# A change to a kernel

A Trainium2 kernel in raw Bass for eight cores. Each change is traced through the code before it is run; then its result is given, and at the end why.

## The inputs

From the reference program:

~~~python
kernel_name = 'mk_hybrid_d1_jaxref_r4_1393a5'
~~~

The reference program's inputs, by name, type and shape, before any split over the cores:

~~~text
L0_attn_a_hidden_states: float32 [16, 1024, 256]
L0_attn_a_Wq: float32 [256, 256]
L0_attn_a_bq: float32 [256]
L0_attn_a_Wk: float32 [256, 256]
L0_attn_a_bk: float32 [256]
L0_attn_a_Wv: float32 [256, 256]
L0_attn_a_bv: float32 [256]
L0_attn_a_Wo: float32 [256, 256]
L0_attn_a_bo: float32 [256]
L0_attn_a_gru_const: float32 [1, 16, 1, 1]
L0_attn_a_gru_W: float32 [8, 16]
L0_attn_a_gru_b: float32 [8]
L0_attn_a_rel_embed: float32 [80, 16]
L0_attn_b_Wqa: float32 [256, 64]
L0_attn_b_Wqb: float32 [64, 256]
L0_attn_b_Wkva: float32 [256, 32]
L0_attn_b_Wkvb: float32 [32, 128]
L0_attn_b_Wout: float32 [256, 256]
L0_attn_b_bout: float32 [256]
L0_ffn_rhs: float32 [256, 256]
~~~

## The kernel

This version passes the check below. Parts that the changes do not touch are left out, as marked.

~~~python
from contextlib import ExitStack
import numpy as np
import concourse.bass as bass
from concourse import mybir
ALU = mybir.AluOpType
ACT = mybir.ActivationFunctionType
F32 = mybir.dt.float32
BF16 = mybir.dt.bfloat16
AX_X = mybir.AxisListType.X
CORES = 8
P = 128
N = 1024
# ... lines 13 to 152 left out
def wait_past(eng, sem, value):
    if value > 0:
        eng.wait_ge(sem, value)
def front_a(nc, a, ident, identb, eps, qw, rs, tabs, tabsb, skew, far_rows, rs_row, gall, q1, k1, kd1, g1, gate1, vt, B, shared,
# ... lines 157 to 162 left out
    def wait_parts_stored(eng, b):
        for j in range(QK):
            eng.wait_ge(s_qk_out[j], 16 * (b + 1))
        for m in range(KE):
            eng.wait_ge(s_kd_out[m], 16 * (b + 1))
    def wait_gates_stored(eng, b):
        eng.wait_ge(s_g_out, G_OUTS * 16 * (b + 1))
    def wait_stored(eng, b):
        wait_parts_stored(eng, b)
        wait_gates_stored(eng, b)
# ... lines 173 to 184 left out
        def sem(name):
            return nc.alloc_semaphore("fa_" + name)
# ... lines 187 to 635 left out
                        for t in range(VG):
                            at = (half * VG + t) * P
                            for k in range(KE):
                                i = pe.matmul(vg[half][:, t, 0:E + 2 * H], hT[:, k, at:at + P], wvg[:, k, :],
                                              start=(k == 0), stop=(k == KE - 1))
                        i.then_inc(s_v, 1)
                def project_qk(b, j):
                    pe.wait_ge(s_vt, 2 * b + 1)
                    wait_past(pe, s_ev, QK * b + j - 1)
                    w, m = j // KE, j % KE
                    for c in range(2):
                        for k in range(KE):
                            i = pe.matmul(qp[:, j % 2, c * BANK:(c + 1) * BANK], wqk[:, w, k, m * P:(m + 1) * P],
                                          hT[:, k, c * BANK:(c + 1) * BANK], start=(k == 0), stop=(k == KE - 1))
                    i.then_inc(s_qk, 1)
                def turn_weights():
                    pe.wait_ge(s_w, W_QUANT)
                    pe.wait_ge(s_vt, 2)
                    for k in range(KE):
                        for t in range(KE):
                            i = pe.transpose(wt_ps[:, k, t * P:(t + 1) * P], wquant[:, t, k * P:(k + 1) * P], identb[:])
                    i.then_inc(s_wt, 1)
                def turn_gates(b):
                    pe.wait_ge(s_gp, GATE * (b + 1))
                    pe.wait_ge(s_vt, 2 * (b + 1))
                    for t in range(NT):
                        pe.transpose(gate_tp[:, t * P // BANK, t * P % BANK:t * P % BANK + P], z[:, 3, t, :], ident[:])
                        i = pe.transpose(gtp[0:3 * H, t * P:(t + 1) * P], gs[:, t].rearrange("p s h -> p (s h)"), identb[:])
                    i.then_inc(s_gt, 1)
                table_rows()
                pe.wait_ge(w_in, 16 * W_LOADS)
                for b in range(B):
                    turn_h(b)
                    project_v_gates(b)
                    project_qk(b, 0)
                    project_qk(b, 1)
                    if b == 0:
                        turn_weights()
                    project_qk(b, 2)
                    turn_gates(b)
                    project_qk(b, 3)
    return Front(load_tables, wait_parts_stored, wait_stored)
def attend(nc, tag, B, life, ident, identb, q, k, values, o, inverse, shared, early, pending, far=None, selectors=None):
    causal = far is None
    KG = 1 if causal else G
    K0 = SH_ROW + 3
    KT = K0 if causal else K_FAR
    with ExitStack() as ctx:
        def sb(name, shape, dt):
            return ctx.enter_context(nc.sbuf_tensor(tag + name, shape, dt))
        def sem(name):
            return ctx.enter_context(nc.semaphore(tag + name))
        prob = sb("prob", [P, 2, G, N], F32)
        QA = [early[0] if n == 0 else sb(f"QA{n}", [K0 if causal else K_ODD, G, N], BF16) for n in range(SETS)]
        KA = [early[1] if n == 0 else sb(f"KA{n}", [KT, KG, N], BF16) for n in range(SETS)]
        if not causal:
            DA = [early[3] if n == 0 else sb(f"DA{n}", [P, G, N // 2], BF16) for n in range(SETS)]
            above = sb("above", [P, 2, N // 2], F32)
        OS, rows01, maskb = shared.out, shared.rows01, shared.maskb
        mx = sb("mx", [P, 2, G, NT], F32)
        mrest = sb("mrest", [P, G * NT], F32)
        mparts = sb("mparts", [P, 3, G * NT], BF16)
        mT = sb("mT", [3 * G * NT, P], BF16)
        ROW = G * N // P
        den, iden, iparts = shared.den, shared.iden, shared.iparts
        if not causal:
            kd, g1, gate, far_rows, gall, tabs, tabsb, (bf16_tables_in, f32_tables_in) = far
            table_landed = 16 * P // STRIP
            gates = sb("gates", [P, G, N], F32)
            near = sb("near", [P, 2, NEAR], F32)
            DGB = shared.item[:].rearrange("p k n -> p (k n)").bitcast(BF16).rearrange("p (t g c) -> p t g c", t=NT, g=G)
        sc = ctx.enter_context(nc.psum_tensor(tag + "sc", [P, 2, N], F32))
        mp = ctx.enter_context(nc.psum_tensor(tag + "mp", [P, 2, BANK], F32))
        op = ctx.enter_context(nc.psum_tensor(tag + "op", [P, N], F32))
        mtp = mp[:, 1, :].bitcast(BF16)
        s_set = sem("prepared")
        s_ones = sem("ones")
        s_select_in = None if causal else sem("selectors_in")
        s_select = None if causal else sem("selectors_bf16")
        s_masked = sem("later_keys_cleared") if causal else None
# ... lines 716 to 721 stand in the diff
        s_exp = sem("exp_done")
        PV_0 = 2
        s_pv = sem("key_block_summed")
        s_max_mm = sem("max_scores_ready")
        MAX_0 = 2
        s_max = sem("max_done")
        s_m = sem("max_parts")
        M_STEPS = 5 if causal else 4
        s_mt = sem("max_transposed")
        s_mT = sem("max_copied")
        s_sh = [sem(f"shift_in{n}") for n in range(SETS)]
        OS_0 = 1
        s_os = life.enter_context(nc.semaphore(tag + "out_copied"))
        O_0 = G * 16
        s_o = life.enter_context(nc.semaphore(tag + "out_stored"))
        DEN_0 = 16
        s_den = life.enter_context(nc.semaphore(tag + "sums_in"))
        s_item = life.enter_context(nc.semaphore(tag + "first_item_in"))
        s_inv = life.enter_context(nc.semaphore(tag + "inverse_steps"))
        I_0 = 3 * 16
        s_i = life.enter_context(nc.semaphore(tag + "inverses_stored"))
        PROD_0 = 1
        s_prod = None if causal else sem("near_products")
        NEAR_0 = 2
        s_near = None if causal else sem("near_added")
        s_gates = [None if causal else sem(f"gates_in{n}") for n in range(2)]
        s_dgb = None if causal else sem("gate_diagonals_bf16")
        FIRST_BANKS = 8
        loads = 13 if causal else 18
        early_loads = loads + (1 if causal else 2)
        last = B * HG
        todo_s = score_units(causal)
        todo_m = max_units() if causal else [(i, (g,), 0, N) for i in range(NT) for g in range(G)]
        SU, MU = len(todo_s), len(todo_m)
        assert MU % 2 == 0 and SU % 2 == 0
        through = [sum(u[0] <= j for u in todo_s) for j in range(NT)]
        max_through = [sum(u[0] <= i for u in todo_m) for i in range(NT)]
        steps = []
        for u, (j, heads, _) in enumerate(todo_s):
            of_block = through[j] - (through[j - 1] if j > 0 else 0)
            share = u - (through[j] - of_block)
            lo = P * (j - 1) if causal else 0
            at = [lo + (N - lo) // P * part // of_block * P for part in (share, share + 1)]
            steps.append((u, j - 1, *at) if j > 0 else (u, None, 0, 0))
        tail = P * (NT - 1) if causal else 0
        quarter = max(P, (N - tail) // 4)
        steps += [(None, NT - 1, lo, lo + quarter) for lo in range(tail, N, quarter)]
        width = [(len(todo_s[u][1]) * (N - todo_s[u][2]) if u is not None else 0) + 4 * (hi - lo)
                 for u, _, lo, hi in steps]
        max_width = [len(u[1]) * (u[3] - u[2]) + 64 for u in todo_m]
        done = [sum(width[:i + 1]) / sum(width) for i in range(len(steps))]
        max_done = [sum(max_width[:m]) / sum(max_width) for m in range(MU)]
        TURN_AT = max(i for i in range(len(steps)) if done[i] <= 1 - LEAD[causal])
        behind = range(TURN_AT + 2, len(steps))
        EARLY = sum(m < 1 - done[TURN_AT + 1] for m in max_done)
        plan = [[] for _ in steps]
        for m in range(MU):
            if m < EARLY:
                plan[behind[m * len(behind) // EARLY]].append((2, m))
            else:
                share = (max_done[m] - max_done[EARLY]) / (1 - max_done[EARLY]) * done[TURN_AT]
                plan[next(i for i in range(len(steps)) if done[i] > share)].append((1, m))
        def planned(i, b, hg):
            units = []
            for ahead, m in plan[i]:
                if not (isinstance(b, int) and b * HG + hg + ahead >= last):
                    nb, nh = following(b, hg) if ahead == 1 else following(*following(b, hg))
                    units.append((b * HG + hg + ahead, nb, nh, m))
            return units
        def visit(eng, turn):
            if B > 1:
                for b in range(B - 1):
                    for hg in range(HG):
                        turn(b, hg, False)
            for hg in range(HG):
                turn(B - 1, hg, hg == HG - 1)
        def score_view(u, heads, lo):
            w = N - lo
            if len(heads) == 1:
                return sc[:, u % 2, lo:].unsqueeze(1)
# ... lines 802 to 807 left out
        def pair_banks(n, u):
            at = u % 4 if n == 0 else 0
            both = mp if at == 0 else (op[:] if at == 3 else sc[:, at - 1]).rearrange("p (k c) -> p k c", k=2)
            return both[:, 0], both[:, 1]
# ... lines 812 to 817 left out
        def invert(vec, n, step):
# ... lines 819 to 822 left out
            elif step == 1:
                vec.wait_ge(s_inv, 5 * n + 1)
                vec.tensor_copy(iparts[:, 0], iden[:, 0]).then_inc(s_inv, 1)
            elif step == 2:
                vec.wait_ge(s_inv, 5 * n + 2)
                vec.tensor_tensor(iden[:, 1], iden[:, 0], iparts[:, 0], ALU.subtract).then_inc(s_inv, 1)
            elif step == 3:
                vec.wait_ge(s_inv, 5 * n + 3)
                vec.tensor_copy(iparts[:, 1], iden[:, 1]).then_inc(s_inv, 1)
            elif step == 4:
# ... lines 833 to 857 left out
        with nc.Block() as block:
            @block.sync
            def _(sp):
# ... lines 861 to 892 left out
                for s, start in ((s_exp, EXP_0), (s_pv, PV_0), (s_max, MAX_0), (s_os, OS_0), (s_o, O_0),
# ... lines 894 to 917 left out
                def turn(b, hg, final):
                    n = b * HG + hg
                    if not causal:
                        sp.wait_ge(s_prod, PROD_0 + SU * n)
                        load_gates(b, hg, 1)
                    if not (isinstance(b, int) and b == B - 1 and hg >= HG - 2):
                        b2, h2 = following(*following(b, hg))
                        if (b2, h2) == (B - 1, 0):
                            if causal:
                                pending.wait_stored(sp)
                            else:
                                pending.wait_stored(sp, B - 1)
                        if n > 0:
                            sp.wait_ge(s_pv, PV_0 + NT * n)
                        load(b2, h2)
                    store_inverse(sp, n)
                    if not causal and not final:
                        sp.wait_ge(s_prod, PROD_0 + SU * n + through[max(j for j in range(NT) if near_columns(j)[0] < BANK)])
                        load_gates(*following(b, hg), 0)
                    if not final:
                        shift(n + 1)
                    if n == last - 2:
                        sp.wait_ge(s_o, O_0 + G * 16 * HG)
                        sp.wait_ge(s_i, I_0 + 3 * 16 * (HG + 1))
                        sp.dma_start(shared.inv_sums, inverse[1].rearrange("q r n -> (q r) n")).then_inc(s_item, 16)
                        sp.dma_start(shared.item[:], o[0].rearrange("(k p) n -> p k n", p=P)).then_inc(s_item, 16)
                    if not final:
                        store_group(sp, b, hg)
                visit(sp, turn)
            @block.gpsimd
            def _(pool):
                def clear_later_keys(b, hg, final):
                    n = b * HG + hg
                    for j in range(NT):
                        pool.wait_ge(s_exp, EXP_0 + SU * n + through[j])
                        own = prob[:, j % 2, :, j * P:(j + 1) * P]
                        pool.affine_select(out=own, in_=own, pattern=[[0, G], [1, P]], compare_op=ALU.is_ge, fill=0.0,
                                           base=0, channel_multiplier=-1).then_inc(s_masked, 1)
                def diagonals(b, hg, t):
                    gate = gall[:, b, t, hg * G:(hg + 1) * G].unsqueeze(2).to_broadcast([P, G, P])
                    pool.tensor_tensor(DGB[:, t], ident[:].unsqueeze(1).to_broadcast([P, G, P]), gate,
                                       ALU.mult).then_inc(s_dgb, 1)
                def turn(b, hg, final):
                    n = b * HG + hg
                    after_next = None
                    if not (isinstance(b, int) and b == B - 1 and hg >= HG - 2):
                        after_next = following(*following(b, hg))
                    if b == 0:
                        pool.wait_ge(f32_tables_in[hg], table_landed)
                    for u, (j, (g,), _) in enumerate(todo_s):
                        lo, hi, place = near_columns(j)
                        if u == 0:
                            pool.wait_ge(s_gates[0], 16 * (n + 1))
                        if g == 0 and hi > BANK and near_columns(j - 1)[1] <= BANK:
                            pool.wait_ge(s_gates[1], 16 * (n + 1))
                        pool.wait_ge(s_near, NEAR_0 + SU * n + u - 1)
                        pool.tensor_tensor(near[:, u % 2, 0:hi - lo], gates[:, g, lo:hi], tabs[:, hg * G + g, place],
                                           ALU.mult).then_inc(s_prod, 1)
                        if g == G - 1 and j > 0 and after_next:
                            pool.wait_ge(s_max, MAX_0 + MU * (n + 1) + max_through[j - 1])
                            diagonals(*after_next, j - 1)
                    if after_next:
                        pool.wait_ge(s_max, MAX_0 + MU * (n + 1) + max_through[NT - 1])
                        diagonals(*after_next, NT - 1)
                if causal:
                    visit(pool, clear_later_keys)
                else:
                    for t in range(NT):
                        diagonals(0, 0, t)
                    for t in range(NT):
                        pool.wait_ge(s_max, MAX_0 + max_through[t])
                        diagonals(*following(0, 0), t)
                    visit(pool, turn)
            @block.scalar
            def _(act):
                def copy_out(n):
                    act.wait_ge(s_pv, PV_0 + NT * (n + 1))
                    act.wait_ge(s_o, O_0 + G * 16 * n)
                    act.wait_ge(s_den, DEN_0 + 16 * n)
                    if n == 0 and not causal:
# ... lines 998 to 1003 stand in the diff
                def odd_after(n, u):
                    if u == 0:
                        odd_above(n, 0)
                    if u + 1 < MU:
                        odd_above(n, u + 1)
                def turn(b, hg, final):
                    n = b * HG + hg
                    for i, (u, *_) in enumerate(steps):
                        maxima = [] if causal else planned(i, b, hg)
                        for m in maxima[:2]:
                            odd_after(m[0], m[3])
                        if u is not None:
                            j, heads, lo = todo_s[u]
                            if causal:
                                act.wait_ge(s_scores, SU * n + u + 1)
                            else:
                                act.wait_ge(s_near, NEAR_0 + SU * n + u + 1)
                            act.wait_ge(s_pv, PV_0 + NT * n + j - 1)
                            act.activation(prob[:, j % 2, heads[0]:heads[-1] + 1, lo:], score_view(u, heads, lo),
                                           ACT.Exp).then_inc(s_exp, 1)
                        for m in maxima[2:]:
                            odd_after(m[0], m[3])
                    copy_out(n)
                if not causal:
                    for u in range(MU):
                        odd_after(0, u)
                    for u in range(EARLY):
                        odd_after(1, u)
                    pending.wait_parts_stored(act, B - 1)
                visit(act, turn)
            @block.vector
            def _(vec):
                def max_unit(n, u):
# ... lines 1037 to 1043 stand in the diff
                        return
                    vec.reduce_max(mx[:, lo // BANK, heads[0]:heads[-1] + 1, i],
                                   max_bank(n, u)[:, 0:len(heads) * (hi - lo)].rearrange("p (g c) -> p g c", g=len(heads)),
                                   AX_X).then_inc(s_max, 1)
                def shift_parts(n):
                    flat = mx[:, 0].rearrange("p g i -> p (g i)")
                    vec.wait_ge(s_max, MAX_0 + MU * (n + 1))
                    if causal:
                        vec.tensor_tensor(mx[:, 0, :, NT // 2:], mx[:, 0, :, NT // 2:], mx[:, 1, :, NT // 2:],
                                          ALU.max).then_inc(s_m, 1)
                        vec.wait_ge(s_m, M_STEPS * n + 1)
                    if not isinstance(n, int) or n > 0:
                        vec.wait_ge(s_mT, n)
                    vec.tensor_scalar(mparts[:, 0], flat, -1.0, None, ALU.mult).then_inc(s_m, 1)
                    vec.wait_ge(s_m, M_STEPS * (n + 1) - 3)
                    vec.scalar_tensor_tensor(out=mrest[:], in0=flat, scalar=-1.0, in1=mparts[:, 0],
                                             op0=ALU.mult, op1=ALU.subtract).then_inc(s_m, 1)
                    vec.wait_ge(s_m, M_STEPS * (n + 1) - 2)
                    vec.tensor_copy(mparts[:, 1], mrest[:]).then_inc(s_m, 1)
                    vec.wait_ge(s_m, M_STEPS * (n + 1) - 1)
                    vec.tensor_tensor(mparts[:, 2], mrest[:], mparts[:, 1], ALU.subtract).then_inc(s_m, 1)
                def copy_turned(n):
                    vec.wait_ge(s_mt, n + 1)
                    vec.tensor_copy(mT[:], mtp[0:3 * G * NT, 0:P]).then_inc(s_mT, 1)
                if not causal:
                    for n in range(1, SETS):
                        vec.memset(DA[n][SH_ROW:], 0.0).then_inc(s_zero, 1)
                vec.memset(den[:], 1.0).then_inc(s_ones, 1)
                vec.wait_ge(s_ones, 1)
                for u in range(MU):
                    max_unit(0, u)
                shift_parts(0)
                copy_turned(0)
                if not causal:
                    vec.wait_ge(s_select_in, 32)
                    vec.tensor_copy(shared.iselb[:].rearrange("r k p -> r (k p)"), OS[0:3 * H, 0:KE * P]).then_inc(s_select, 1)
                    vec.tensor_copy(maskb[:], OS[:, KE * P:(KE + 1) * P]).then_inc(s_select, 1)
                for u in range(EARLY):
                    max_unit(1, u)
                def add_near(n, u):
                    lo, hi, _ = near_columns(todo_s[u][0])
                    vec.wait_ge(s_scores, SU * n + u + 1)
                    vec.wait_ge(s_prod, PROD_0 + SU * n + u + 1)
                    vec.tensor_tensor(sc[:, u % 2, lo:hi], sc[:, u % 2, lo:hi], near[:, u % 2, 0:hi - lo],
                                      ALU.add).then_inc(s_near, 1)
                def turn(b, hg, final):
                    n = b * HG + hg
                    for i, (u, *_) in enumerate(steps):
                        maxima = planned(i, b, hg)
                        if len(maxima) > 1:
                            m = maxima.pop(0)
                            max_unit(m[0], m[3])
                        if not causal and u is not None:
                            add_near(n, u)
                        for m in maxima:
                            max_unit(m[0], m[3])
                        invert(vec, n, i - SU // 2)
                        if not final and i == TURN_AT:
                            shift_parts(n + 1)
                        if not final and i == TURN_AT + 1:
                            vec.wait_ge(s_sh[n % SETS], 48 * (n // SETS + 1))
                            copy_turned(n + 1)
                visit(vec, turn)
            @block.tensor
            def _(pe):
                def pieces(pairs):
                    seen, cuts = set(), []
                    for lo, hi, how in pairs:
                        for c0, c1 in cut([], lo, hi):
                            cuts.append((c0, c1, how, c0 // BANK not in seen))
                            seen.add(c0 // BANK)
                    return cuts
                def scores(n, hg, u):
                    at = n % SETS
                    j, heads, first = todo_s[u]
                    keys = slice(j * P, (j + 1) * P)
                    pe.wait_ge(s_exp, EXP_0 + SU * n + u - 1)
                    if causal:
                        for g in heads:
                            base, opens = 0, True
                            if len(heads) > 1:
                                per_bank = len(heads) // 2
                                base = g % len(heads) // per_bank * BANK + g % per_bank * (N - first) - first
                                opens = g % per_bank == 0
                            for c0, c1 in cut([], base + first, base + N):
                                i = pe.matmul(sc[:, u % 2, c0:c1], KA[at][0:K0, 0, keys],
                                              QA[at][0:K0, g, c0 - base:c1 - base], start=opens, stop=True,
                                              skip_group_check=True)
                    else:
                        g = heads[0]
                        split = near_columns(j)[0]
                        todo = [(0, split, K_FAR), (split, N, K_NEAR)]
                        for c0, c1, rows, opens in pieces(todo):
                            i = pe.matmul(sc[:, u % 2, c0:c1], KA[at][0:rows, g, keys], QA[at][0:rows, g, c0:c1],
                                          start=opens, stop=True, skip_group_check=True)
                    i.then_inc(s_scores, 1)
                def bias(bank, i, g, hg, odd):
                    c0, c1 = max(0, P * i - BEFORE), min(N, P * (i + 1) + BEFORE)
                    at = c0 - P * i + BEFORE
                    head = hg * G + g
                    x = pe.matmul(bank[:, c0 // 2:c1 // 2], DGB[:, i, g, :], tabsb[:, head, at + odd:at + c1 - c0:2],
                                  start=False, stop=True, skip_group_check=True)
                    if c1 < N and not odd:
                        x = pe.matmul(bank[:, c1 // 2:], DGB[:, i, g, :],
                                      tabsb[:, head, NEAR:NEAR + 1].to_broadcast([P, (N - c1) // 2]),
                                      start=False, stop=True, skip_group_check=True)
                    return x
                def differences(n, u):
# ... lines 1152 to 1161 stand in the diff
                def pair_scores(n, hg, u):
                    i, (g,), *_ = todo_m[u]
                    if u == 0:
                        if n < HG:
                            pe.wait_ge(bf16_tables_in[hg], table_landed)
                        if n > 0:
                            pe.wait_ge(s_mT, n)
                        differences(n, 0)
                        bias(pair_banks(n, 0)[1], i, g, hg, 1).then_inc(s_diff, 1)
                    if n == 0:
                        wait_past(pe, s_max, MAX_0 + u - 3)
                    else:
                        pe.wait_ge(s_max, MAX_0 + MU * n + u)
                    at = n % SETS
                    even = pair_banks(n, u)[0]
                    pe.matmul(even, QA[at][0:EVEN_ROWS, g, i * P:(i + 1) * P], KA[at][0:EVEN_ROWS, g, 0::2],
                              start=True, stop=True, skip_group_check=True)
                    if u + 1 < MU:
                        differences(n, u + 1)
                    bias(even, i, g, hg, 0).then_inc(s_max_mm, 1)
                    if u + 1 < MU:
                        i, (g,), *_ = todo_m[u + 1]
                        bias(pair_banks(n, u + 1)[1], i, g, hg, 1).then_inc(s_diff, 1)
                def max_scores(n, hg, u):
                    if not causal:
                        pair_scores(n, hg, u)
                        return
                    at = n % SETS
                    i, heads, lo, hi = todo_m[u]
                    bank = max_bank(n, u)
                    pe.wait_ge(s_max, MAX_0 + MU * n + max(u - (FIRST_BANKS if n == 0 else 2) + 1, 1 - MAX_0))
                    if u in (0, 1) and n == 1:
                        pe.wait_ge(s_mT, 1)
                    elif u == 1 and (not isinstance(n, int) or n > 0):
                        pe.wait_ge(s_mT, n)
                    for g in heads:
                        base = (g - heads[0]) * (hi - lo) - lo
                        x = pe.matmul(bank[:, base + lo:base + hi], QA[at][0:K0, g, i * P:(i + 1) * P],
                                      KA[at][0:K0, 0, lo:hi], start=(g == heads[0]), stop=True, skip_group_check=True)
                        if hi == (i + 1) * P:
                            x = pe.matmul(bank[:, base + hi - P:base + hi], identb[:], maskb[:], start=False,
                                          stop=True, skip_group_check=True)
                    x.then_inc(s_max_mm, 1)
                def turn_maxima(n):
                    pe.wait_ge(s_m, M_STEPS * (n + 1))
                    pe.transpose(mtp[0:3 * G * NT, 0:P], mparts[:].rearrange("p s m -> p (s m)"), identb[:]).then_inc(s_mt, 1)
                pe.wait_ge(early[2], 16 * early_loads)
                for u in range(MU):
                    max_scores(0, 0, u)
                turn_maxima(0)
                pe.wait_ge(s_set, 16 * (SETS - 1) * (1 if causal else 2))
                pe.wait_ge(s_ld[1], 16 * loads)
                for u in range(EARLY):
                    max_scores(1, 1, u)
                def sums(n, b, hg, j, lo, hi):
                    if causal:
                        pe.wait_ge(s_masked, NT * n + j + 1)
                    else:
                        pe.wait_ge(s_exp, EXP_0 + SU * n + through[j])
                    if j == 0 and lo == 0:
                        pe.wait_ge(s_os, OS_0 + n)
                    for g in range(G):
                        head = hg if causal else hg * G + g
                        for c0, c1 in cut([], lo, hi):
                            x = pe.matmul(op[VW * g:VW * g + VS, c0:c1], values[:, b, j, head, :],
                                          prob[:, j % 2, g, c0:c1], start=(j == 0 and c0 % BANK == 0),
                                          stop=(j == NT - 1), tile_position=(0, VW * g), skip_group_check=True)
                    if hi == N:
                        x.then_inc(s_pv, 1)
                def turn(b, hg, final):
                    n = b * HG + hg
                    pe.wait_ge(s_sh[n % SETS], 48 * (n // SETS + 1))
                    for i, (u, j, lo, hi) in enumerate(steps):
                        maxima = planned(i, b, hg)
                        if maxima and maxima[0][3] == 0:
                            coming = maxima[0][0]
                            early_one = 1 if coming % SETS == 0 else 0
                            pe.wait_ge(s_ld[coming % SETS], 16 * loads * (coming // SETS + 1 - early_one))
                        if len(maxima) > 1:
                            m = maxima.pop(0)
# ... lines 1242 to 1260 left out
        def sem(name):
            return ctx.enter_context(nc.semaphore(tag + name))
# ... lines 1263 to 1792 left out
~~~

## The check

Each version is built for the chip and then run in the instruction-level simulator with its race detector on. The run must end, and the outputs must be finite and agree with the reference within bounds. A version can fail by a data race, a semaphore race, a deadlock, NaN or inf, wrong values, a read of memory that it has not written, or a refusal by the build. The simulator fills memory that was never written with NaN and refuses most reads of bytes that still belong to an earlier tile.

## Change 1, to the kernel above

~~~diff
--- before.py
+++ after.py
@@ -716,6 +716,15 @@
         s_zero = None if causal else sem("difference_rows_cleared")
         s_diff = None if causal else sem("odd_less_even_ready")
         s_above = None if causal else sem("odd_above_even")
+        s_above_dve = None if causal else sem("odd_above_even_by_vector")
+        OWN = 4
+        def above_by_vector(u):
+            return u % OWN == OWN - 1
+        def wait_above(eng, unit):
+            if above_by_vector(unit):
+                wait_past(eng, s_above_dve, (unit + 1) // OWN)
+            else:
+                wait_past(eng, s_above, unit + 1 - (unit + 1) // OWN)
         s_ld = [sem(f"group_in{n}") for n in range(SETS)]
         s_scores = sem("scores_ready")
         EXP_0 = 2
@@ -998,6 +1007,8 @@
                         act.wait_ge(s_select, 2)
                     act.activation(OS[:], op[:], ACT.Copy).then_inc(s_os, 1)
                 def odd_above(n, u):
+                    if above_by_vector(u):
+                        return
                     act.wait_ge(s_diff, MU * n + u + 1)
                     act.wait_ge(s_max, MAX_0 + MU * n + u - 1)
                     act.activation(above[:, u % 2], pair_banks(n, u)[1], ACT.Relu).then_inc(s_above, 1)
@@ -1037,7 +1048,12 @@
                     i, heads, lo, hi = todo_m[u]
                     vec.wait_ge(s_max_mm, MU * n + u + 1)
                     if not causal:
-                        vec.wait_ge(s_above, MU * n + u + 1)
+                        if above_by_vector(u):
+                            vec.wait_ge(s_diff, MU * n + u + 1)
+                            vec.wait_ge(s_max, MAX_0 + MU * n + u - 1)
+                            vec.tensor_scalar(above[:, u % 2], pair_banks(n, u)[1], 0.0, None,
+                                              ALU.max).then_inc(s_above_dve, 1)
+                        wait_above(vec, MU * n + u)
                         vec.tensor_tensor_reduce(out=above[:, u % 2], in0=pair_banks(n, u)[0], in1=above[:, u % 2],
                                                  scale=1.0, scalar=LOWEST, op0=ALU.add, op1=ALU.max,
                                                  accum_out=mx[:, 0, heads[0], i:i + 1]).then_inc(s_max, 1)
@@ -1152,10 +1168,10 @@
                     i, (g,), *_ = todo_m[u]
                     if u % G == 0:
                         pe.wait_ge(s_dgb, NT * n + i + 1)
-                    if n == 0:
-                        wait_past(pe, s_above, u - 3)
-                    else:
-                        pe.wait_ge(s_above, MU * n + u)
+                    if n > 0:
+                        wait_above(pe, MU * n + u - 1)
+                    elif u > 3:
+                        wait_above(pe, u - 4)
                     at = n % SETS
                     pe.matmul(pair_banks(n, u)[1], QA[at][EVEN_ROWS:K_ODD, g, i * P:(i + 1) * P],
                               DA[at][EVEN_ROWS:K_ODD, g, :], start=True, stop=True, skip_group_check=True)
~~~

### Trace

1. Hunks in order.
   - Hunk 1 adds semaphore `s_above_dve`, `OWN = 4`, the predicate `above_by_vector(u)` (true for u = 3, 7, 11, ...), and `wait_above`, which picks one of two semaphores and a count.
   - Hunk 2 makes ACT's `odd_above` return for those units. The read of `pair_banks(n, u)[1]`, the write of `above[:, u % 2]` and the `s_above` increment go with it.
   - Hunk 3, in DVE's `max_unit`, adds waits on `s_diff` and `s_max` and a `tensor_scalar` max with 0.0 from `pair_banks(n, u)[1]` into `above[:, u % 2]`. It increments `s_above_dve`, and `wait_above` then stands before the reduce.
   - Hunk 4, in PE's `differences`, replaces the waits on `s_above` by `wait_above(pe, MU * n + u - 1)` for n > 0 and `wait_above(pe, u - 4)` for n == 0 with u > 3.

2. Counts. Far from causal, `todo_m` has NT * G units. `N` is 1024 and `P` is 128, so with blocks of P rows NT is 8 and MU is a multiple of 8. Therefore `(MU * n + u) % 4 == u % 4`, and the predicate gives the same answer on a unit within a group and on a global unit. For global unit 3, the DVE count is (3+1)//4 = 1, the first DVE increment. For global unit 4, the ACT count is 5 - 1 = 4, since units 0, 1, 2 and 4 have incremented. For unit 7 the DVE count is 2. For the last unit MU-1 it is MU/4. The arithmetic closes in every case.

3. Is the new operand legal? `vec.tensor_scalar(above[:, u % 2], pair_banks(n, u)[1], 0.0, None, ALU.max)` has one PSUM input, an immediate and an F32 SBUF output. The Trainium skill's PSUM page lets VectorE read PSUM and limits an instruction to one PSUM tensor input, so this form is within the rule. `max(x, 0)` equals Relu for finite x.

4. Is the same-engine read-after-write on `above` ordered? The reduce reads `above[:, u % 2]` that the preceding DVE instruction wrote. The Trainium skill's Vector engine page warns that the drain is no visibility fence. `wait_above(vec, MU * n + u)` waits for `s_above_dve` at (unit+1)//4, which is exactly the increment of that `tensor_scalar`. It is ordered.

5. Is the slot of `above` free before the new write? At n = 0, u = 3 the slot is 1, last read by the reduce of unit 1. `vec.wait_ge(s_max, MAX_0 + MU * n + u - 1)` asks for 2 + 2 = 4; beyond the start value 2, that is two reduces done, units 0 and 1. The next ACT write to slot 1, unit 5, waits for 2 + 4 = 6, so units 0 to 3 are reduced. Both directions hold.

6. n = 0 on the PE. `pair_banks(0, u)` rotates over four pairs. `differences(0, 4)` reuses pair 0 and waits for unit 0, done by ACT: `s_above` >= 1. `differences(0, 7)` reuses pair 3 and waits for unit 3, done by DVE: `s_above_dve` >= 1. Can DVE reach unit 3 by then? `differences(0, 7)` is issued inside `pair_scores(0, 0, 6)`. By then PE has issued `bias(even, ...).then_inc(s_max_mm, 1)` for units 0 to 5, so `s_max_mm` reaches 6 and unit 3 needs only 4. Set 0 proceeds. The last one, `differences(0, MU-1)`, waits for unit MU-5, again four behind.

7. The group change. `differences(1, 0)` waits for unit MU - 1, a DVE unit, count MU/4. Pair 0 was last used at n = 0 by ACT's unit MU - 4. DVE's queue waited for that unit's `s_above` before its reduce, and its unit MU-1 comes later. Moreover `turn_maxima(0)` sits between on the PE and waits for `s_m`, which follows all MU reduces. `mtp`, in `mp[:, 1]`, is covered by `s_mT` >= 1 at u == 0. No gap appears here.

8. n = 1, with one bank pair only: `at = u % 4 if n == 0 else 0`. The PE's order inside `pair_scores(1, hg, u)` is: wait `s_max` for unit u-1; the even matmul; `differences(n, u + 1)`; `bias(even, i, g, hg, 0).then_inc(s_max_mm, 1)`; then the odd bias of u+1 with `s_diff`.
   - u = 0: `differences(1, 1)` waits for unit MU, an ACT unit. ACT's `odd_above(1, 0)` needs only `s_diff` >= MU + 1 and `s_max` for earlier units. The former came from the odd bias issued at u == 0. It clears.
   - u = 1 and u = 2: the same, since the waited units MU+1 and MU+2 are ACT's and ACT does not wait on `s_max_mm`.
   - u = 3: `differences(1, 4)` calls `wait_above(pe, MU + 3)`, so `s_above_dve` must reach (MU+4)//4 = MU/4 + 1.

9. Who supplies that increment? Only DVE's `tensor_scalar` for n = 1, u = 3. Ahead of it in `max_unit` stands `vec.wait_ge(s_max_mm, MU * n + u + 1)`, asking for MU + 4. The MU+4th increment of `s_max_mm` belongs to the `bias(even, ...)` of unit 3, which the PE issues only after `differences(1, 4)` has passed its wait. PE waits on DVE and DVE waits on PE.

10. Could another engine break the cycle? `s_max_mm` is incremented in the non-causal path only by that `bias` call. ACT returns early for u = 3, so nothing there adds to `s_above_dve`. The old code had no such ring because ACT read the odd bank independently of `s_max_mm`. The condition `u + 1 < MU` holds at u = 3, because MU is at least 8.

11. Is the point reached? Units of group 1 run either in the `EARLY` loops or in `planned`, and all MU of them run whatever EARLY is, as `last` exceeds 1 (the code handles `n + 1`, `last - 2` and SETS). If unit 3 comes within the early loop, the stop is before the first `turn`; otherwise it is within it. DVE is equally in-order, so no reordering skips the wait.

12. Weighing. Counts, slots and operand legality hold, and set 0 runs through thanks to four bank pairs. From group 1 on, the single pair makes PE wait for DVE's relu of unit 3 before giving the `s_max_mm` increment DVE waits for first. This holds on every schedule and no race was found ahead of it. The forecast is a deadlock between the tensor and vector engines.

Verdict before the run: it deadlocks (chance of passing: 2 in 100).

### Result

The version deadlocked.

~~~text
DeadlockException: Deadlock detected!
simulate(): machine quiescent with 46 timeline(s) still parked — deadlock:
  core 0 I-1118: parked on SemWait { wait: SyncWait { sync_type: semaphore, id: 145, ant_name: Some("Anear_added"), wait_mode: sem_ge_imm, wait_value: Some(4), wait_reg: None }, receive_overhead_ns: 35 }
  core 0 I-1827: parked on SemWait { wait: SyncWait { sync_type: semaphore, id: 121, ant_name: Some("Aodd_less_even_ready"), wait_mode: sem_ge_imm, wait_value: Some(37), wait_reg: None }, receive_overhead_ns: 4 }
  core 0 I-3275: parked on SemWait { wait: SyncWait { sync_type: semaphore, id: 130, ant_name: Some("Amax_scores_ready"), wait_mode: sem_ge_imm, wait_value: Some(36), wait_reg: None }, receive_overhead_ns: 11 }
  core 0 I-5302: parked on SemWait { wait: SyncWait { sync_type: semaphore, id: 123, ant_name: Some("Aodd_above_even_by_vector"), wait_mode: sem_ge_imm, wait_value: Some(9), wait_reg: None }, receive_overhead_ns: 29 }
[cut]
~~~

## Trying a fix

Step 9 found this ring. With MU = 32, I-5302 is PE's wait for `s_above_dve` at 9 in `differences(1, 4)`, I-3275 DVE's for `s_max_mm` at 36, and I-1827 ACT's for `s_diff` at 37. The relu needs ACT's place, one unit ahead, before that `s_max_mm` wait.

~~~diff
--- before.py
+++ after.py
@@ -1049,13 +1049,13 @@
                     vec.wait_ge(s_max_mm, MU * n + u + 1)
                     if not causal:
-                        if above_by_vector(u):
-                            vec.wait_ge(s_diff, MU * n + u + 1)
-                            vec.wait_ge(s_max, MAX_0 + MU * n + u - 1)
-                            vec.tensor_scalar(above[:, u % 2], pair_banks(n, u)[1], 0.0, None,
-                                              ALU.max).then_inc(s_above_dve, 1)
                         wait_above(vec, MU * n + u)
                         vec.tensor_tensor_reduce(out=above[:, u % 2], in0=pair_banks(n, u)[0], in1=above[:, u % 2],
                                                  scale=1.0, scalar=LOWEST, op0=ALU.add, op1=ALU.max,
                                                  accum_out=mx[:, 0, heads[0], i:i + 1]).then_inc(s_max, 1)
+                        if u + 1 < MU and above_by_vector(u + 1):
+                            vec.wait_ge(s_diff, MU * n + u + 2)
+                            vec.wait_ge(s_max, MAX_0 + MU * n + u)
+                            vec.tensor_scalar(above[:, (u + 1) % 2], pair_banks(n, u + 1)[1], 0.0, None,
+                                              ALU.max).then_inc(s_above_dve, 1)
                         return
                     vec.reduce_max(mx[:, lo // BANK, heads[0]:heads[-1] + 1, i],
~~~

The relu of unit 3 now follows the reduce of unit 2 and needs only `s_diff` at MU + 4, which `pair_scores` of unit 2 supplies. PE in unit 3 already waits for that reduce, so no later DVE work enters its wait. Slot 1 is free once unit 1 is reduced, and the counts stay the same. The new risk is DVE waiting for the odd bias right after a reduce; PE issues it in the same call, so a pass is likely. Chance of passing: 90 in 100.

The patched version passed the check.

The run confirms that the ring is gone and that no second fault showed; it was not run on a chip. The patch cures the fault and keeps the relu on DVE. It gives up some freedom: DVE waits there for `s_diff` before its next work. "The relu needs ACT's place, one unit ahead" is too strong: just ahead of unit 3's own `s_max_mm` wait the relu would open this ring too. Not every earlier place serves. Ahead of unit 1's reduce, DVE would wait for an `s_diff` that PE gives only after that reduce. "No later DVE work enters its wait" leaves out the relu itself, which follows the reduce and which PE's wait in `differences(1, 4)` needs. "Needs only `s_diff`" omits `vec.wait_ge(s_max, MAX_0 + MU * n + u)`.

## Why change 1 failed

In-order queues deadlock when each stands at a wait whose increment lies behind the other's wait. The rule comes from the code's semaphore counts. Before the change, ACT read the odd bank without waiting for its own unit's `s_max_mm`, which kept the single pair at n > 0 free of this ring.

A chip would hang too (not run): the Trainium skill's page on debugging hangs lists unsatisfiable semaphore waits as a cause.

The trace in hindsight. The forecast was right, by the true cause. Steps 8 and 9 decided it, and both hold. The passing run of the patched version, which moves DVE's `tensor_scalar` and its waits and leaves the counts alone, agrees with step 2 on the counts.

The failing run points to an answer for what step 11 left open, where the stop falls. A wait for `near_added` at 4, from a start value of 2, is reached in Pool's order only after one `add_near`, so the stop likely lies inside the first `turn`, not in the early loop. Step 2 took NT = 8 from N and P while the line setting NT is left out; MU = 32 agrees with it. The trace named no second fault, and none appeared.

To carry over. When part of a consumer's work moves to another in-order engine, list the waits already standing ahead of the new instruction there, and check that none needs an increment the producer issues only after that work, especially where buffering drops from four bank pairs to one.
